# A change to a kernel

A Trainium2 kernel in raw Bass for eight cores. Each change is traced through the code before it is run; then its result is given, and at the end why.

## The inputs

From the reference program:

~~~python
kernel_name = 'mk_seq_postln_d1_jaxref_1024_e854fa'
def setup_inputs(seed: int = 0):
    np.random.seed(seed)
    _w = jnp.asarray
    def _L0_attn_setup():
        import jax, jax.numpy as jnp
        import numpy as np
        B, S, D = (2, 2048, 1024)
        H = 16
        HD = D // H
        def _rope_tables(seq_len, head_dim, dtype):
            pos = jnp.arange(seq_len, dtype=dtype)
            inv = jnp.power(10000.0, -2.0 * jnp.arange(head_dim // 2, dtype=dtype) / head_dim)
            ang = pos[:, None] * inv[None, :]
            cos_pos = jnp.repeat(jnp.cos(ang), 2, axis=-1)
            sin_pos = jnp.repeat(jnp.sin(ang), 2, axis=-1)
            return (cos_pos, sin_pos)
        def _rotate_half_interleaved(x):
            x2 = jnp.stack([-x[..., 1::2], x[..., 0::2]], axis=-1)
            return x2.reshape(x.shape)
        key = jax.random.key(seed)
        ks = jax.random.split(key, 4)
        scale = 1.0 / np.sqrt(D)
        return {'hidden_states': jax.random.normal(ks[0], (B, S, D), jnp.float32), 'Wq': jax.random.normal(ks[1], (D, D), jnp.float32) * scale, 'bq': jnp.zeros((D,), jnp.float32), 'Wk': jax.random.normal(ks[2], (D, D), jnp.float32) * scale, 'bk': jnp.zeros((D,), jnp.float32), 'Wv': jax.random.normal(ks[3], (D, D), jnp.float32) * scale, 'bv': jnp.zeros((D,), jnp.float32)}
    _L0_attn_in = _L0_attn_setup()
    def _L0_ffn_setup():
        import jax, jax.numpy as jnp
        import numpy as np
        DIM = 1024
        def _reference_tuple_inner(x, W_r, W_k, W_v, mu_r, mu_k):
            B, T, C = x.shape
            x_prev = jnp.concatenate([jnp.zeros((B, 1, C), x.dtype), x[:, :-1, :]], axis=1)
            xr = mu_r * x + (1.0 - mu_r) * x_prev
            xk = mu_k * x + (1.0 - mu_k) * x_prev
            r = jax.nn.sigmoid(jnp.einsum('btc,dc->btd', xr, W_r))
            k = jnp.einsum('btc,dc->btd', xk, W_k)
            k_act = jnp.square(jax.nn.relu(k))
            out = r * jnp.einsum('btc,dc->btd', k_act, W_v)
            new_state = x[:, -1, :]
            return (out, new_state)
        key = jax.random.key(seed)
        ks = jax.random.split(key, 6)
        B, T, C = (8, 2048, DIM)
        x = jax.random.normal(ks[0], (B, T, C), dtype=jnp.float32)
        s = 1.0 / np.sqrt(C)
        W_r = jax.random.uniform(ks[1], (C, C), jnp.float32, -s, s)
        W_k = jax.random.uniform(ks[2], (C, C), jnp.float32, -s, s)
        W_v = jax.random.uniform(ks[3], (C, C), jnp.float32, -s, s)
        mu_r = jax.random.uniform(ks[4], (C,), jnp.float32)
        mu_k = jax.random.uniform(ks[5], (C,), jnp.float32)
        return {'x': x, 'W_r': W_r, 'W_k': W_k, 'W_v': W_v, 'mu_r': mu_r, 'mu_k': mu_k}
    _L0_ffn_in = _L0_ffn_setup()
    _d = {
        "L0_attn_hidden_states": _L0_attn_in["hidden_states"],
        "L0_attn_Wq": _L0_attn_in["Wq"],
        "L0_attn_bq": _L0_attn_in["bq"],
        "L0_attn_Wk": _L0_attn_in["Wk"],
        "L0_attn_bk": _L0_attn_in["bk"],
        "L0_attn_Wv": _L0_attn_in["Wv"],
        "L0_attn_bv": _L0_attn_in["bv"],
        "L0_ffn_W_r": _L0_ffn_in["W_r"],
        "L0_ffn_W_k": _L0_ffn_in["W_k"],
        "L0_ffn_W_v": _L0_ffn_in["W_v"],
        "L0_ffn_mu_r": _L0_ffn_in["mu_r"],
        "L0_ffn_mu_k": _L0_ffn_in["mu_k"],
    }
    _x0 = _d["L0_attn_hidden_states"]
    _d["L0_attn_hidden_states"] = jax.random.normal(jax.random.fold_in(jax.random.key(seed), 1), (2, 8192, 1024), dtype=_x0.dtype)
    del _x0
    return _d
~~~

## The kernel

This version passes the check below. Parts that the changes do not touch are left out, as marked.

~~~python
# ... lines 1 to 3 stand in the diff
import concourse.bass as bass
import concourse.mybir as mybir
from concourse.bass_utils import run_bass_kernel_spmd
F32 = mybir.dt.float32
BF16 = mybir.dt.bfloat16
AF = mybir.ActivationFunctionType
ALU = mybir.AluOpType
AX = mybir.AxisListType
BF = ml_dtypes.bfloat16
NCORE = 8
SWAP = [i ^ 1 for i in range(32)]
class Cfg:
    def __init__(self, S=8192, OWN=2048):
# ... lines 17 to 19 left out
        self.NCC = 8
        self.HP = 8
        self.FRAME = OWN + 1
        self.NSUB = OWN // 128 + 1
# ... lines 24 to 29 stand in the diff
    u = 0
    while u < nunit:
        n = 2 - u % 5 if u % 5 < 2 else 5 - u % 5
        n = min(n, (u // per_hp + 1) * per_hp - u)
        out.append((u, n))
        u += n
    return out
LAG = 5
# ... lines 38 to 54 stand in the diff
    if hp == cfg.HP - 1:
        sums.append((gaps[-1] + 4, 2 * cfg.NQT))
    plan = {}
    done = 0
    t = 0
# ... lines 60 to 68 stand in the diff
            t += 1
            continue
        for part in range(use[2]):
# ... lines 72 to 75 left out
        if use[0] == "G1":
# ... lines 77 to 79 left out
    assert not (stream or boundary or sums), (hp, stream, boundary, sums)
    return plan
def build_program(cfg):
    nc = bass.Bass("TRN2", target_bir_lowering=False)
    S, D, HP, NCC = cfg.S, cfg.D, cfg.HP, cfg.NCC
    OWN, FRAME = cfg.OWN, cfg.FRAME
    KT, KC, NSUB, NQT = cfg.KT, cfg.KC, cfg.NSUB, cfg.NQT
    di = lambda n, sh, dt=F32: nc.dram_tensor(n, sh, dt, kind="ExternalInput").ap()
    x_own_d = di("x_own", [FRAME, D])
    x_t_d = di("x_t", [KT, 128, NCC * 512])
    wq_d = di("wq", [D, D]); wk_d = di("wk", [D, D]); wv_d = di("wv", [D, D])
    wrt_d = di("wrt", [D, D]); wk2t_d = di("wk2t", [D, D]); wv2t_d = di("wv2t", [D, D])
    bq_d = di("bq_t", [128, HP]); bk_d = di("bk_t", [128, HP])
    bv_d = di("bv_b", [128, D])
    mur_d = di("mur_t", [128, NCC]); muk_d = di("muk_t", [128, NCC])
    cs_d = di("cs", [KT, 128, 1024], BF16)
# ... lines 96 to 101 left out
    xT_sp = nc.dram_tensor("xT_spill", [KT, 128, NCC * 512], BF16).ap()
# ... lines 103 to 105 left out
    def sem(n):
        return es.enter_context(nc.semaphore(n))
# ... lines 108 to 116 left out
    sel_sb = sbt(es, "sel_sb", [128, KT, 32], BF16)
# ... lines 118 to 125 left out
    wv_sb = [sbt(esw, f"wv_sb{i}", [128, NCC * 512], BF16) for i in range(2)]
    xb = [sbt(esw, f"xb{i}", [128, NCC * 512], BF16) for i in range(3)]
# ... lines 128 to 139 left out
    wk_sb = [sbt(esq, f"wk_sb{i}", [128, NCC * 128], BF16) for i in range(2)]
    wq_sb = [sbt(esq, f"wq_sb{i}", [128, NCC * 128], BF16) for i in range(2)]
    bvb_sb = sbt(esq, "bvb_sb", [128, D], F32)
    cs_sb = [sbt(esq, f"cs_sb{i}", [128, 1024], BF16) for i in range(2)]
    kpre = [sbt(esq, f"kpre{i}", [128, 512], BF16) for i in range(2)]
# ... lines 145 to 149 left out
    ksq = [sbt(esq, f"ksq{i}", [128, 512], BF16) for i in range(4)]
    qsq = [sbt(esq, f"qsq{i}", [128, 512], BF16) for i in range(4)]
    qbsq = sbt(esq, "qbsq", [128, 1], BF16)
# ... lines 153 to 158 left out
    psa_v = [pst(esa, f"psa_v{i}", [128, 512]) for i in range(4)]
    psa_n = pst(esa, "psa_n", [128, 512])
# ... lines 161 to 168 left out
    a_cast = sem("a_cast")
# ... lines 170 to 172 left out
    a_vfull = sem("a_vfull")
    a_vfree = sem("a_vfree")
# ... lines 175 to 177 left out
    a_qsq = sem("a_qsq")
    a_nfull = sem("a_nfull")
    a_nfree = sem("a_nfree")
    a_msq = sem("a_msq")
    a_root = sem("a_root")
    a_mneg = sem("a_mneg")
# ... lines 184 to 189 stand in the diff
        KQ.append(("K", kt))
        if kt < NQT:
            KQ.append(("Q", kt))
    KQ.append(("QB", 0))
    def rope(dve, pre, n, kind, cs, out):
        w = 1 if kind == "QB" else 512
        o = 511 if kind == "QB" else 0
# ... lines 197 to 209 left out
    def add_q(dve, b, qt):
        for h in range(2):
            for half in range(2):
                r = dve.tensor_tensor(
                    qd[b][h][half * 64:half * 64 + 64, qt * 512:(qt + 1) * 512],
# ... lines 215 to 236 left out
    with nc.Block("phA") as blkA:
        @blkA.sync
        def _(sp):
            for dst, src in ((bq_sb, bq_d), (bk_sb, bk_d), (mur_sb, mur_d), (muk_sb, muk_d),
                             (ident32_sb, ident32_d), (sel_sb, sel_d), (ones_sb, ones_d),
                             (maskprev_sb, maskprev_d), (epsv_sb, epsv_d)):
                sp.dma_start(out=dst[tuple([slice(None)] * len(src.shape))],
                             in_=src).then_inc(a_const, 16)
            def load(kt):
                for e in range(2):
                    n = 2 * kt + e
                    if n >= 4:
                        sp.wait_ge(a_cast, n - 3)
                    sp.dma_start(out=xf[n % 4][:, :], in_=x_t_d[kt, :, e * 2048:(e + 1) * 2048]
                                 ).then_inc(a_xin[n % 4], 16)
                if kt >= 2:
                    sp.wait_ge(a_rope, KQ.index(("Q" if kt - 2 < NQT else "K", kt - 2)) + 1)
                sp.dma_start(out=cs_sb[kt % 2][:, :], in_=cs_d[kt, :, :]
                             ).then_inc(a_cs[kt % 2], 16)
            load(0)
            sp.dma_start(out=bvb_sb[:, :], in_=bv_d).then_inc(a_const, 16)
# ... lines 258 to 261 left out
        def _(pool):
            pool.dma_start(out=wk_sb[0].rearrange("p (c m) -> p c m", m=128),
                           in_=wk_d[:, 0:128].rearrange("(c p) m -> p c m", p=128)
                           ).then_inc(a_wk, 16)
            pool.dma_start(out=wv_sb[0].rearrange("p (c m) -> p c m", m=512),
                           in_=wv_d[:, 0:512].rearrange("(c p) m -> p c m", p=128)
                           ).then_inc(a_wv, 16)
            pool.dma_start(out=wq_sb[0].rearrange("p (c m) -> p c m", m=128),
                           in_=wq_d[:, 0:128].rearrange("(c p) m -> p c m", p=128)
# ... lines 271 to 275 left out
            for n, (kind, kt) in enumerate(KQ):
                pool.wait_ge(a_kpre, n + 1)
                if kind == "K":
                    if kt >= 4:
                        pool.wait_ge(a_nfree, kt // 4)
                    pool.tensor_tensor(ksq[kt % 4][:, :], kpre[kt % 2][:, :], kpre[kt % 2][:, :],
                                       ALU.mult).then_inc(a_ksq, 1)
                elif kind == "Q":
                    pool.tensor_tensor(qsq[kt][:, :], qpre[kt % 2][:, :], qpre[kt % 2][:, :],
                                       ALU.mult).then_inc(a_qsq, 1)
# ... lines 286 to 294 stand in the diff
                                       [:, b, :, :]).then_inc(a_vsp[g % 2], 16)
                if kind == "K" and kt == 6:
# ... lines 297 to 302 stand in the diff
                kind, kt = KQ[n]
                if n >= 2:
                    pe.wait_ge(a_kpre, n - 1)
                w = wk_sb[0] if kind == "K" else wq_sb[0]
                for cc in range(NCC):
                    if kind == "QB":
                        r = pe.matmul(psa_k[n % 2][:, 0:1], w[:, cc * 128:(cc + 1) * 128],
                                      xb[(KT - 1) % 3][:, cc * 512 + 511:cc * 512 + 512],
                                      start=(cc == 0), stop=(cc == NCC - 1))
                    else:
                        r = pe.matmul(psa_k[n % 2][:, :], w[:, cc * 128:(cc + 1) * 128],
                                      xb[kt % 3][:, cc * 512:(cc + 1) * 512],
                                      start=(cc == 0), stop=(cc == NCC - 1))
                r.then_inc(a_kfull, 1)
            def k_norms(g):
                pe.wait_ge(a_ksq, 4 * g + 4)
                if g > 0:
                    pe.wait_ge(a_nfree, g)
                for i in range(4):
# ... lines 322 to 363 stand in the diff
                         ).then_inc(a_nfull, 1)
            pe.wait_ge(a_mneg, 1)
            pe.matmul(psa_n[:, 0:1], ones_sb[:, :], mneg_bf[:, 0:1], start=True, stop=True
                      ).then_inc(a_nfull, 1)
        @blkA.scalar
        def _(act):
            act.wait_ge(a_const, 16 * 10)
            n = 0
            def evict():
                kind, kt = KQ[n]
                act.wait_ge(a_kfull, n + 1)
                if kind == "K" and kt >= 2:
                    act.wait_ge(a_rope, KQ.index(("K", kt - 2)) + 1)
                    act.wait_ge(a_ksq, kt - 1)
                elif kind == "Q" and kt >= 2:
                    act.wait_ge(a_rope, KQ.index(("Q", kt - 2)) + 1)
                    act.wait_ge(a_qsq, kt - 1)
                if kind == "QB":
                    act.activation(qbpre[:, :], psa_k[n % 2][:, 0:1], AF.Identity,
                                   bias=bq_sb[:, 0:1], scale=1.0).then_inc(a_kpre, 1)
                else:
                    pre, bias = ((kpre, bk_sb) if kind == "K" else (qpre, bq_sb))
                    act.activation(pre[kt % 2][:, :], psa_k[n % 2][:, :], AF.Identity,
                                   bias=bias[:, 0:1], scale=1.0).then_inc(a_kpre, 1)
            def cast(kt):
                for e in range(2):
                    m = 2 * kt + e
                    act.wait_ge(a_xin[m % 4], 16 * (m // 4 + 1))
                    if kt >= 3 and e == 0:
                        act.wait_ge(a_vfull, 4 * (kt - 2))
                        act.wait_ge(a_kfull, KQ.index(("Q" if kt - 3 < NQT else "K", kt - 3)) + 1)
                    act.copy(xb[kt % 3][:, e * 2048:(e + 1) * 2048], xf[m % 4][:, :]
                             ).then_inc(a_cast, 1)
# ... lines 397 to 410 left out
        def _(dve):
# ... lines 412 to 415 left out
            def rotate():
                kind, kt = KQ[n]
                dve.wait_ge(a_kpre, n + 1)
                if kind != "QB":
                    dve.wait_ge(a_cs[kt % 2], 16 * (kt // 2 + 1))
                pre = {"K": kpre[kt % 2], "Q": qpre[kt % 2], "QB": qbpre}[kind]
                rope(dve, pre, 0, kind, cs_sb[(KT - 1 if kind == "QB" else kt) % 2], None)
                if kind == "K":
                    add_k(dve, 0, kt).then_inc(a_rope, 1)
                elif kind == "Q":
                    add_q(dve, 0, kt).then_inc(a_rope, 1)
                else:
                    add_qb(dve, 0).then_inc(a_rope, 1)
                dve.drain()
            def v_evict(kt, c4):
                m = 4 * kt + c4
                g = kt // 4
                dve.wait_ge(a_vfull, m + 1)
                if kt % 4 == 0 and c4 == 0 and g >= 2:
                    dve.wait_ge(a_vsp[g % 2], 32 * (g // 2))
                ps = psa_v[c4].rearrange("p (b h d) -> p b h d", b=4, h=2)
                bb = bvb_sb[:, 0:512].rearrange("p (b h d) -> p b h d", b=4, h=2)
                dve.tensor_tensor(v5[:, :, c4 * 16 + kt, :, 0:64], ps[:, 0:2], bb[:, 0:2],
                                  ALU.add)
                dve.tensor_tensor(vsa5[g % 2][:, :, c4, kt % 4, :, 0:64], ps[:, 2:4], bb[:, 2:4],
                                  ALU.add).then_inc(a_vfree, 1)
# ... lines 442 to 448 stand in the diff
                        rotate()
                        n += 1
                if kt < NQT:
                    rotate()
                    n += 1
                if kt % 4 == 1 and kt > 4:
# ... lines 455 to 467 stand in the diff
            guard_negative(dve).then_inc(a_mneg, 1)
            dve.wait_ge(a_nfull, 7)
            dve.tensor_copy(mhat_sb[:, 0:1], psa_n[:, 0:1])
# ... lines 471 to 480 left out
    ps_s = pst(esb, "ps_s", [128, 5 * 512])
    ps_x = pst(esb, "ps_x", [128, 512])
# ... lines 483 to 489 stand in the diff
    b_cs = [sem(f"b_cs{i}") for i in range(2)]
    b_vin = [sem(f"b_vin{i}") for i in range(2)]
    b_vsp = [sem(f"b_vsp{i}") for i in range(2)]
    b_vst = sem("b_vst")
# ... lines 494 to 500 left out
    b_jfull = sem("b_jfull")
    b_jfree = sem("b_jfree")
    b_pre = sem("b_pre")
    b_rope = sem("b_rope")
    b_ksq = sem("b_ksq")
    b_qsq = sem("b_qsq")
# ... lines 507 to 509 left out
    b_mhat = sem("b_mhat")
# ... lines 511 to 514 left out
    UPH = NQT * 2 * KC
    NU = HP * UPH
    NSEG = HP * NQT * 2
    GROUPS = exp_groups(NU, UPH)
    GROUP_OF = [g for g, (u, k) in enumerate(GROUPS) for _ in range(k)]
    SLOTS = [[u - hp * UPH for u in range(hp * UPH, (hp + 1) * UPH) if u % 5 == 1]
             for hp in range(HP)]
# ... lines 522 to 524 left out
    def gaps(hp):
        return [0 if hp == 0 and m == 0 else
                min(t for t, u in enumerate(SLOTS[hp])
                    if GROUP_OF[hp * UPH + u] > last_values(hp * 2 * NQT + m - 1))
                for m in range(2 * NQT)]
    PLAN = [side_work(hp, cfg, SLOTS[hp], gaps(hp)) for hp in range(HP)]
    def slot_of(g):
        u = GROUPS[g][0] + GROUPS[g][1] - 1
        hp = u // UPH
        if u - hp * UPH in SLOTS[hp]:
            return hp, SLOTS[hp].index(u - hp * UPH)
        return None
    VALUES = [[] for _ in range(len(GROUPS) + 1)]
    for v in range(NU):
        seg = v // KC
        g = GROUP_OF[v + LAG] if v + LAG < NU else len(GROUPS)
# ... lines 541 to 550 stand in the diff
            kind, i, part, parts = PLAN[hp][t]
            if part == parts - 1:
# ... lines 553 to 564 stand in the diff
            return JUSE[hp, "Q", kt]
        return JUSE[hp, "V" if hp < 4 else "K", kt]
# ... lines 567 to 595 stand in the diff
                sp.dma_start(out=v4[:, hp % 2, :, :],
                             in_=v_sp[hp].rearrange("p c (k x) -> p (c k) x", x=130)
                             ).then_inc(b_vin[hp % 2], 16)
            for hp in range(HP - 1):
# ... lines 600 to 603 left out
                if hp + 1 == 4:
                    load_v(4)
# ... lines 606 to 623 stand in the diff
                pool.dma_start(out=wq_sb[hp % 2].rearrange("p (c m) -> p c m", m=128),
                               in_=wq_d[:, hp * 128:(hp + 1) * 128]
                               .rearrange("(c p) m -> p c m", p=128)).then_inc(b_w[hp % 2], 16)
            def store_ctx(m):
                hp, qt = m // NQT, m % NQT
                pool.wait_ge(b_ctxn, 2 * (m + 1))
                pool.dma_start(
                    out=ctx_sp[1 + qt * 512:1 + (qt + 1) * 512, hp * 128:(hp + 1) * 128]
# ... lines 632 to 634 left out
            def load_ffw(w_d, bufs):
                for i in range(2):
# ... lines 637 to 643 stand in the diff
                    pool.wait_ge(b_jfull, JUSE[3, "V", KT - 1])
                    load_ffw(wrt_d, wv_sb)
# ... lines 646 to 652 stand in the diff
                for t in sorted(PLAN[hp]):
# ... lines 654 to 670 stand in the diff
                        if hp > 0:
                            pool.wait_ge(b_mhat, hp)
                        pool.tensor_tensor(qsq[i][:, :], qpre[i % 2][:, :], qpre[i % 2][:, :],
                                           ALU.mult).then_inc(b_qsq, 1)
                    elif kind == "QB":
                        pre += 1
# ... lines 677 to 685 stand in the diff
                            in_=vsb[g % 2].rearrange("p (t m) -> p t m", t=4)
                        ).then_inc(b_vsp[g % 2], 16)
                    elif kind == "T":
                        seg = hp * 2 * NQT + i - 2
                        if seg % 2 == 1:
                            store_ctx(seg // 2)
                    elif kind == "BP":
# ... lines 693 to 698 left out
            store_ctx(HP * NQT - 1)
        @blkB.tensor
        def _(pe):
            def scores(u):
                hp, seg, w = u // UPH, u // KC, u % KC
                qt, h = (seg // 2) % NQT, seg % 2
# ... lines 705 to 707 left out
                pe.matmul(ps_s[:, bank * 512:(bank + 1) * 512],
                          kd[hp % 2][h][row:row + 64, (w // 2) * 128:(w // 2 + 1) * 128],
                          qd[hp % 2][h][row:row + 64, qt * 512:(qt + 1) * 512],
                          start=True, stop=True).then_inc(b_qk, 1)
            def values(u, last):
# ... lines 713 to 721 left out
                for half in (1 - last, last):
# ... lines 723 to 729 left out
            juse = 0
            def take_j():
# ... lines 732 to 744 stand in the diff
                                      xt, start=st, stop=en)
                    elif kind == "Q":
                        r = pe.matmul(ps_j[:, :], wq_sb[(hp + 1) % 2][:, cc * 128:(cc + 1) * 128],
                                      xt, start=st, stop=en)
                    elif kind == "QB":
                        r = pe.matmul(ps_j[:, 0:1],
                                      wq_sb[(hp + 1) % 2][:, cc * 128:(cc + 1) * 128],
                                      xt[:, 511:512], start=st, stop=en)
                    else:
                        r = pe.matmul(ps_j[:, :], xt[:, hp * 128:(hp + 1) * 128],
                                      wv_sb[1][:, cc * 512:(cc + 1) * 512], start=st, stop=en)
# ... lines 756 to 764 left out
            def norms(hp, kind, i):
                if kind == "N":
                    pe.wait_ge(b_ksq, hp * KT + 4 * i + 4)
                    for m in range(4):
                        r = pe.matmul(ps_j[0:32, :], sel_sb[:, 4 * i + m, :], ksq[m][:, :],
                                      start=(m == 0), stop=(m == 3))
                else:
                    pe.wait_ge(b_qsq, (hp + 1) * (NQT + 1))
                    for qt in range(NQT):
                        pe.matmul(ps_j[0:32, :], sel_sb[:, qt, :], qsq[qt][:, :],
                                  start=(qt == 0), stop=False)
# ... lines 776 to 803 left out
            for g, (u, k) in enumerate(GROUPS):
                for m in range(u, u + k):
                    scores(m)
                if slot_of(g) is not None and slot_of(g)[1] in PLAN[u // UPH]:
# ... lines 808 to 823 left out
                    if part == parts - 1:
                        r.then_inc(b_jfull, 1)
# ... lines 826 to 831 left out
            ctx_transposes(NSEG - 1).then_inc(b_jfull, 1)
        @blkB.scalar
        def _(act):
            for g, (u, k) in enumerate(GROUPS):
                hp = u // UPH
                if u % UPH == 0 and hp > 0:
                    act.wait_ge(b_mhat, hp)
# ... lines 839 to 842 left out
                if hp + 1 < HP and u <= AT[hp, "G1"] + 6 < u + k:
                    act.wait_ge(b_msq, hp + 1)
                    guard_root(act).then_inc(b_root, 1)
                if u <= AT[hp, "BS"] + 2 < u + k:
                    act.wait_ge(b_jfull, JUSE[hp, "BS", 0])
# ... lines 848 to 852 left out
        def _(dve):
# ... lines 854 to 860 left out
            def normalize(seg):
# ... lines 862 to 868 left out
                    ctxn[m % 2].rearrange("p (s d) -> p s d", s=4)[:, :, h * 64:h * 64 + 64],
                    ps[:, :, 0:64], rl_sb[:, :].unsqueeze(2).to_broadcast([128, 4, 64]), ALU.mult
# ... lines 871 to 878 stand in the diff
                                      None, ALU.add).then_inc(b_jfree, 1)
# ... lines 880 to 898 stand in the diff
                        ps_j.rearrange("p (t h d) -> p t h d", t=4, h=2),
                        bvb_sb[:, 512:1024].rearrange("p (t h d) -> p t h d", t=4, h=2),
                        ALU.add).then_inc(b_jfree, 1)
                    dve.drain().then_inc(b_vst, 1)
                elif kind == "N":
                    dve.reduce_max(nrm_sb[:, i:i + 1], ps_j[0:32, :], axis=AX.X
                                   ).then_inc(b_jfree, 1)
                elif kind == "QN":
# ... lines 907 to 910 left out
                elif kind == "G1":
                    guard_products(dve, ps_j).then_inc(b_jfree, 1)
                    dve.drain().then_inc(b_msq, 1)
                elif kind == "G2":
                    dve.tensor_copy(mhat_sb[:, hp + 1:hp + 2], ps_j[:, 0:1]
                                    ).then_inc(b_jfree, 1)
                    dve.drain().then_inc(b_mhat, 1)
                elif kind == "BP":
# ... lines 919 to 926 left out
                    r.then_inc(b_jfree, 1)
                    dve.drain().then_inc(b_bnd, 1)
# ... lines 929 to 935 stand in the diff
                rope(dve, pre, 0, kind, cs_sb[n % 2], None)
            def rotated(hp, kind, i):
                add = {"K": add_k, "Q": add_q, "QB": add_qb}[kind]
                if kind == "QB":
                    add_qb(dve, (hp + 1) % 2).then_inc(b_rope, 1)
                else:
                    add(dve, (hp + 1) % 2, i).then_inc(b_rope, 1)
# ... lines 943 to 952 left out
            for g in range(len(GROUPS)):
                if slot_of(g) is not None:
                    hp, t = slot_of(g)
                    kind, i = last_part(hp, t - 2)
                    if kind in ("K", "Q", "QB"):
                        rotated(hp, kind, i)
                    elif kind == "G1":
# ... lines 960 to 962 left out
                    if kind in ("K", "Q", "QB"):
                        products(hp, kind, i)
                    kind, i = last_part(hp, t)
                    if kind is not None:
                        juse += 1
                        if kind != "BS":
                            dve.wait_ge(b_jfull, juse)
# ... lines 970 to 974 left out
            dve.wait_ge(b_jfull, juse + 1)
# ... lines 976 to 1020 left out
    NT = NQT
    def block(s):
        return xbd[0:1, :] if s == 0 else x1n[(s - 1) % 12][:, :]
    with nc.Block("phC") as blkC:
        @blkC.sync
        def _(sp):
            for i in range(2):
                sp.wait_ge(b_csp[i], 16 * HP * NQT // 2)
            sp.wait_ge(b_bout, 32 * HP)
            def load(s):
                if s >= 2:
                    sp.wait_ge(c_add, s - 1)
                row, n = (0, 1) if s == 0 else (1 + (s - 1) * 128, 128)
                if s > 12:
                    m = s - 13
                    sp.wait_ge(c_out[m % 4], 16 * (m // 4 + 1))
                sp.dma_start(out=xo[s % 2][0:n, :], in_=x_own_d[row:row + n, :]
                             ).then_inc(c_xo[s % 2], 16)
                sp.dma_start(out=block(s), in_=ctx_sp[row:row + n, :]).then_inc(c_cg[s % 2], 16)
            def store(m):
                sp.wait_ge(c_y, m + 1)
# ... lines 1042 to 1051 left out
            for i in range(4):
                sp.wait_ge(c_out[i], 16 * NT)
        @blkC.tensor
        def _(pe):
# ... lines 1056 to 1115 left out
        def _(act):
# ... lines 1117 to 1181 left out
        def _(pool):
# ... lines 1183 to 1220 left out
        def _(dve):
# ... lines 1222 to 1280 left out
def _host_constants(cfg):
    S, HD = cfg.S, 64
# ... lines 1283 to 1293 left out
def make_in_maps(cfg, x, Wq, bq, Wk, bk, Wv, bv, W_r, W_k2, W_v2, mu_r, mu_k,
                 ncores=NCORE):
    cos, sin, ident32, sel, ones_row = _host_constants(cfg)
    HP = cfg.HP
# ... lines 1298 to 1334 left out
def kernel(L0_attn_hidden_states, L0_attn_Wq, L0_attn_bq, L0_attn_Wk,
           L0_attn_bk, L0_attn_Wv, L0_attn_bv, L0_ffn_W_r, L0_ffn_W_k,
           L0_ffn_W_v, L0_ffn_mu_r, L0_ffn_mu_k):
    cfg = Cfg()
# ... lines 1339 to 1354 left out
~~~

## The check

Each version is built for the chip and then run in the instruction-level simulator with its race detector on. The run must end, and the outputs must be finite and agree with the reference within bounds. A version can fail by a data race, a semaphore race, a deadlock, NaN or inf, wrong values, a read of memory that it has not written, or a refusal by the build. The simulator fills memory that was never written with NaN and refuses most reads of bytes that still belong to an earlier tile.

## Change 1, to the kernel above

~~~diff
--- before.py
+++ after.py
@@ -1,3 +1,4 @@
+import itertools
 import numpy as np
 import ml_dtypes
 from contextlib import ExitStack
@@ -24,6 +25,8 @@
         self.KT = S // 512
         self.KC = S // 128
         self.NQT = OWN // 512
+        first = [self.KT - 3, self.KT - 2, self.KT - 1, self.KT - 4] + list(range(self.KT - 4))
+        self.ORDER = [first] + [list(range(self.KT)) for _ in range(self.HP - 2)]
         self.DT = [(o, min(512, self.FRAME - o)) for o in range(1, self.FRAME, 512)]
 def exp_groups(nunit, per_hp):
     out = []
@@ -38,17 +41,18 @@
 def side_work(hp, cfg, slots, gaps):
     stream = []
     if hp + 1 < cfg.HP:
-        for kt in range(cfg.KT):
+        for p, kt in enumerate(cfg.ORDER[hp]):
             stream.append(("K", kt, 2))
             if hp < 4:
                 stream.append(("V", kt, 2))
             if kt < cfg.NQT:
                 stream.append(("Q", kt, 2))
-            if kt % 4 == 1 and kt > 4:
-                stream.append(("N", kt // 4 - 1, 1))
-        stream += [("QB", 0, 1), ("N", cfg.KT // 4 - 1, 1), ("QN", 0, 1), ("G1", 0, 1)]
+            if kt == cfg.KT - 1:
+                stream.append(("QB", 0, 1))
+            if p % 4 == 1 and p > 4:
+                stream.append(("N", p // 4 - 1, 1))
+        stream += [("N", cfg.KT // 4 - 1, 1), ("QN", 0, 1), ("G1", 0, 1)]
     total = sum(n for _, _, n in stream)
-    first = 5 if hp == 0 else 0
     last = len(slots) - 9
     boundary = [("BS", 0, 4), ("BP", 0, 4)]
     sums = [(gaps[m], m) for m in range(2 * cfg.NQT) if hp > 0 or m > 1]
@@ -60,9 +64,9 @@
     while t < len(slots):
         if sums and t >= sums[0][0]:
             use = ("T", sums.pop(0)[1], 1)
-        elif boundary and t >= ((0, 5) if hp == 0 else (30, 38))[2 - len(boundary)]:
+        elif boundary and t >= (30, 38)[2 - len(boundary)]:
             use = boundary.pop(0)
-        elif stream and t >= first and done * (last - first) <= (t - first) * total:
+        elif stream and done * last <= t * total:
             use = stream.pop(0)
             done += use[2]
         else:
@@ -184,6 +188,7 @@
     a_ones = sem("a_ones")
     a_vsp = [sem(f"a_vsp{i}") for i in range(2)]
     a_qz = sem("a_qz")
+    b_w = [sem(f"b_w{i}") for i in range(2)]
     CONST_N = 11
     KQ = []
     for kt in range(KT):
@@ -286,9 +291,9 @@
                 else:
                     pool.tensor_tensor(qbsq[:, :], qbpre[:, :], qbpre[:, :], ALU.mult
                                        ).then_inc(a_qsq, 1)
-                if kind == "K" and kt % 4 == 3:
-                    g = kt // 4
-                    pool.wait_ge(a_vfree, 4 * (kt + 1))
+                if kind == "QB" or (kind == "K" and kt % 4 == 3 and kt < KT - 1):
+                    g = kt // 4 if kind == "K" else KT // 4 - 1
+                    pool.wait_ge(a_vfree, 16 * (g + 1))
                     for b in range(2):
                         pool.dma_start(out=v_sp[2 + b, :, :, g * 520:(g + 1) * 520],
                                        in_=vsa[g % 2].rearrange("p (b c m) -> p b c m", b=2, c=4)
@@ -297,6 +302,10 @@
                     pool.dma_start(out=wv_sb[1].rearrange("p (c m) -> p c m", m=512),
                                    in_=wv_d[:, 512:1024].rearrange("(c p) m -> p c m", p=128)
                                    ).then_inc(a_wv1, 16)
+                    for dst, src in ((wk_sb, wk_d), (wq_sb, wq_d)):
+                        pool.dma_start(out=dst[1].rearrange("p (c m) -> p c m", m=128),
+                                       in_=src[:, 128:256].rearrange("(c p) m -> p c m", p=128)
+                                       ).then_inc(b_w[1], 16)
         @blkA.tensor
         def _(pe):
             def kq_proj(n):
@@ -322,42 +331,52 @@
                     r = pe.matmul(psa_n[0:32, :], sel_sb[:, 4 * g + i, :], ksq[i][:, :],
                                   start=(i == 0), stop=(i == 3))
                 r.then_inc(a_nfull, 1)
+            def v_proj(kt, c4):
+                m = 4 * kt + c4
+                if m >= 4:
+                    pe.wait_ge(a_vfree, m - 3)
+                for cc in range(NCC):
+                    r = pe.matmul(psa_v[c4][:, :],
+                                  xb[kt % 3][:, cc * 512 + c4 * 128:cc * 512 + c4 * 128 + 128],
+                                  wv_sb[0][:, cc * 512:(cc + 1) * 512],
+                                  start=(cc == 0), stop=(cc == NCC - 1))
+                r.then_inc(a_vfull, 1)
+            def q_norms():
+                pe.wait_ge(a_qsq, NQT + 1)
+                pe.wait_ge(a_nfree, 4)
+                for qt in range(NQT):
+                    pe.matmul(psa_n[0:32, :], sel_sb[:, qt, :], qsq[qt][:, :],
+                              start=(qt == 0), stop=False)
+                pe.matmul(psa_n[0:32, 0:1], sel_sb[:, NQT, :], qbsq[:, :], start=False, stop=True
+                          ).then_inc(a_nfull, 1)
             pe.wait_ge(a_const, 16 * 10)
             pe.wait_ge(a_wk, 16)
             n = 0
-            for kt in range(KT):
+            for kt in range(KT - 1):
                 pe.wait_ge(a_cast, 2 * (kt + 1))
                 kq_proj(n)
                 n += 1
                 if kt == 0:
                     pe.wait_ge(a_wv, 16)
                 for c4 in range(4):
-                    m = 4 * kt + c4
-                    if m >= 4:
-                        pe.wait_ge(a_vfree, m - 3)
-                    for cc in range(NCC):
-                        r = pe.matmul(psa_v[c4][:, :],
-                                      xb[kt % 3][:, cc * 512 + c4 * 128:cc * 512 + c4 * 128 + 128],
-                                      wv_sb[0][:, cc * 512:(cc + 1) * 512],
-                                      start=(cc == 0), stop=(cc == NCC - 1))
-                    r.then_inc(a_vfull, 1)
+                    v_proj(kt, c4)
                 if kt < NQT:
                     if kt == 0:
                         pe.wait_ge(a_wq, 16)
                     kq_proj(n)
                     n += 1
-                if kt == KT - 1:
-                    kq_proj(n)
                 if kt % 4 == 1 and kt > 4:
                     k_norms(kt // 4 - 1)
+            kt = KT - 1
+            pe.wait_ge(a_cast, 2 * (kt + 1))
+            kq_proj(n)
+            kq_proj(n + 1)
+            v_proj(kt, 0)
+            v_proj(kt, 1)
             k_norms(3)
-            pe.wait_ge(a_qsq, NQT + 1)
-            pe.wait_ge(a_nfree, 4)
-            for qt in range(NQT):
-                pe.matmul(psa_n[0:32, :], sel_sb[:, qt, :], qsq[qt][:, :],
-                          start=(qt == 0), stop=False)
-            pe.matmul(psa_n[0:32, 0:1], sel_sb[:, NQT, :], qbsq[:, :], start=False, stop=True
-                      ).then_inc(a_nfull, 1)
+            v_proj(kt, 2)
+            q_norms()
+            v_proj(kt, 3)
             pe.wait_ge(a_nfree, 5)
             pe.transpose(psa_n[0:1, 0:32], nrm_sb[:, 5:6], ident32_sb[0:32, 0:32])
             pe.transpose(psa_n[0:1, 32:64], nrm_sb[:, 4:5], ident32_sb[0:32, 0:32]
@@ -442,7 +461,7 @@
             def norm_max(i):
                 dve.wait_ge(a_nfull, i + 1)
                 dve.reduce_max(nrm_sb[:, i:i + 1], psa_n[0:32, :], axis=AX.X)
-            for kt in range(KT):
+            for kt in range(KT - 1):
                 for c4 in range(4):
                     v_evict(kt, c4)
                     if c4 == 1:
@@ -455,13 +474,20 @@
                     dve.wait_ge(a_nfull, kt // 4)
                     dve.reduce_max(nrm_sb[:, kt // 4 - 1:kt // 4], psa_n[0:32, :], axis=AX.X
                                    ).then_inc(a_nfree, 1)
+            kt = KT - 1
+            v_evict(kt, 0)
             rotate()
+            n += 1
+            v_evict(kt, 1)
             dve.wait_ge(a_nfull, 4)
             dve.reduce_max(nrm_sb[:, 3:4], psa_n[0:32, :], axis=AX.X)
             dve.drain()
             dve.reduce_max(nrm_sb[:, 5:6], nrm_sb[:, 0:4], axis=AX.X).then_inc(a_nfree, 1)
+            v_evict(kt, 2)
             dve.wait_ge(a_nfull, 5)
             dve.reduce_max(nrm_sb[:, 4:5], psa_n[0:32, :], axis=AX.X).then_inc(a_nfree, 1)
+            rotate()
+            v_evict(kt, 3)
             dve.wait_ge(a_nfull, 6)
             guard_products(dve, psa_n).then_inc(a_msq, 1)
             dve.wait_ge(a_root, 1)
@@ -483,7 +509,6 @@
     ps_y = pst(esb, "ps_y", [128, 512])
     ps_j = pst(esb, "ps_j", [128, 512])
     vsb5 = [v.rearrange("p (b k h d) -> p b k h d", b=4, k=4, h=2) for v in vsb]
-    b_w = [sem(f"b_w{i}") for i in range(2)]
     b_xin = [sem(f"b_xin{i}") for i in range(3)]
     b_xin0 = [sem(f"b_xin0{i}") for i in range(3)]
     b_spill = [sem(f"b_spill{i}") for i in range(3)]
@@ -541,10 +566,16 @@
         VALUES[max(g, last_values(seg - 1) + 2) if seg > 0 else g].append(v)
     def v_at(c):
         return (c % 4) * 16 + c // 4
-    def tiles_rotated(n):
-        return sum(1 + (m % KT < NQT) + (m % KT == KT - 1) for m in range(n + 1))
+    def x_tile(n):
+        return cfg.ORDER[n // KT][n % KT]
+    def place(hp, kt):
+        return hp * KT + cfg.ORDER[hp].index(kt)
+    def x_buf(n):
+        return (n + 1) % 3
     JUSE = {}
     AT = {}
+    ROTATED = [0] * ((HP - 1) * KT)
+    QSQ = {}
     uses = 0
     for hp in range(HP):
         for t in sorted(PLAN[hp]):
@@ -553,12 +584,22 @@
                 uses += 1
                 JUSE[hp, kind, i] = uses
                 AT[hp, kind] = hp * UPH + SLOTS[hp][t]
+                if kind in ("K", "Q", "QB"):
+                    ROTATED[place(hp, KT - 1 if kind == "QB" else i)] += 1
+                if kind in ("Q", "QB"):
+                    QSQ[hp, kind, i] = len(QSQ) + 1
+    ROTATED = list(itertools.accumulate(ROTATED))
+    def projected(hp):
+        return max(JUSE[hp, kind, i] for p, kind, i in JUSE
+                   if p == hp and kind in ("K", "Q", "QB"))
     def x_landed(n):
-        first = 0 if n < KT else KT
-        return ((b_xin0 if n < KT else b_xin)[n % 3],
+        first = 3 if n < KT else KT
+        return ((b_xin0 if n < KT else b_xin)[x_buf(n)],
                 16 * sum(m % 3 == n % 3 for m in range(first, n + 1)))
+    def spilled(n):
+        return b_spill[x_buf(n)], 16 * (n // 3 + 1)
     def tile_used(n):
-        hp, kt = n // KT, n % KT
+        hp, kt = n // KT, x_tile(n)
         if kt == KT - 1:
             return JUSE[hp, "QB", 0]
         if kt < NQT:
@@ -567,29 +608,30 @@
     with nc.Block("phB") as blkB:
         @blkB.sync
         def _(sp):
-            for i in range(2):
-                sp.wait_ge(a_vsp[i], 64)
-            NT = (HP - 1) * KT
             def load(n):
                 if n >= KT:
                     sp.wait_ge(b_jfull, tile_used(n - 3))
                     if n < KT + 3:
-                        sp.wait_ge(b_spill[n % 3], 16 * ((n - 3) // 3 + 1))
+                        sp.wait_ge(*spilled(n - 3))
                     if n < 2 * KT:
-                        sp.wait_ge(b_spill[n % KT % 3], 16 * (n % KT // 3 + 1))
-                    sp.dma_start(out=xb[n % 3][:, :], in_=xT_sp[n % KT, :, :]
-                                 ).then_inc(b_xin[n % 3], 16)
+                        sp.wait_ge(*spilled(place(0, x_tile(n))))
+                    sp.dma_start(out=xb[x_buf(n)][:, :], in_=xT_sp[x_tile(n), :, :]
+                                 ).then_inc(b_xin[x_buf(n)], 16)
                 if n >= 2:
-                    sp.wait_ge(b_rope, tiles_rotated(n - 2))
-                sp.dma_start(out=cs_sb[n % 2][:, :], in_=cs_d[n % KT, :, :]
+                    sp.wait_ge(b_rope, ROTATED[n - 2])
+                sp.dma_start(out=cs_sb[n % 2][:, :], in_=cs_d[x_tile(n), :, :]
                              ).then_inc(b_cs[n % 2], 16)
                 if n < KT:
-                    sp.wait_ge(*x_landed(n))
-                    sp.dma_start(out=xT_sp[n, :, :], in_=xb[n % 3][:, :]
-                                 ).then_inc(b_spill[n % 3], 16)
+                    if n >= 3:
+                        sp.wait_ge(*x_landed(n))
+                    sp.dma_start(out=xT_sp[x_tile(n), :, :], in_=xb[x_buf(n)][:, :]
+                                 ).then_inc(b_spill[x_buf(n)], 16)
             def load_v(hp):
                 sp.wait_ge(b_ctx, 2 * (hp - 1) * 2 * NQT)
                 sp.wait_ge(b_bnd, hp - 1)
+                if hp == 2:
+                    for i in range(2):
+                        sp.wait_ge(a_vsp[i], 64)
                 if hp >= 4:
                     for i in range(2):
                         sp.wait_ge(b_vsp[i], 16 * 2 * 4)
@@ -606,18 +648,15 @@
         @blkB.gpsimd
         def _(pool):
             def load_x(n):
-                if n >= 3:
-                    pool.wait_ge(b_jfull, tile_used(n - 3))
-                    pool.wait_ge(b_spill[n % 3], 16 * (n // 3))
-                pool.dma_start(out=xb[n % 3][:, :], in_=x_t_d[n, :, :]).then_inc(b_xin0[n % 3], 16)
-            for n in range(3):
-                load_x(n)
+                pool.wait_ge(b_jfull, tile_used(n - 3))
+                pool.wait_ge(*spilled(n - 3))
+                pool.dma_start(out=xb[x_buf(n)][:, :], in_=x_t_d[x_tile(n), :, :]
+                               ).then_inc(b_xin0[x_buf(n)], 16)
             for b in range(2):
                 pool.memset(vsb5[b][:, :, :, :, 64:65], 1.0).then_inc(b_ones, 1)
             def load_w(hp):
-                if hp >= 2:
-                    if hp > 2:
-                        pool.wait_ge(b_jfull, JUSE[hp - 3, "QB", 0])
+                if hp > 2:
+                    pool.wait_ge(b_jfull, projected(hp - 3))
                 pool.dma_start(out=wk_sb[hp % 2].rearrange("p (c m) -> p c m", m=128),
                                in_=wk_d[:, hp * 128:(hp + 1) * 128]
                                .rearrange("(c p) m -> p c m", p=128)).then_inc(b_w[hp % 2], 16)
@@ -637,7 +676,6 @@
                     pool.dma_start(out=bufs[i][:, 0:4 * D].rearrange("p (c m) -> p c m", m=D),
                                    in_=w_d[i * 512:(i + 1) * 512, :]
                                    .rearrange("(c p) m -> p c m", p=128)).then_inc(b_ffw, 16)
-            load_w(1)
             pre = 0
             for hp in range(HP):
                 if hp == 5:
@@ -646,7 +684,7 @@
                 elif hp == 6:
                     load_ffw(wv2t_d, wv2_sb)
                 elif hp == 7:
-                    pool.wait_ge(b_jfull, JUSE[6, "QB", 0])
+                    pool.wait_ge(b_jfull, projected(6))
                     load_ffw(wk2t_d, xb)
                 if 1 <= hp < HP - 1:
                     load_w(hp + 1)
@@ -654,17 +692,18 @@
                     kind, i, part, parts = PLAN[hp][t]
                     if part < parts - 1:
                         continue
-                    n = hp * KT + i
                     if kind == "K":
+                        n = place(hp, i)
+                        p = n % KT
+                        if 3 <= n + 2 < KT:
+                            load_x(n + 2)
                         pre += 1
                         pool.wait_ge(b_pre, pre)
                         if n >= 4:
-                            pool.wait_ge(b_mhat, hp) if i < 4 else pool.wait_ge(
-                                b_jfull, JUSE[hp, "N", i // 4 - 1])
-                        pool.tensor_tensor(ksq[i % 4][:, :], kpre[n % 2][:, :],
+                            pool.wait_ge(b_mhat, hp) if p < 4 else pool.wait_ge(
+                                b_jfull, JUSE[hp, "N", p // 4 - 1])
+                        pool.tensor_tensor(ksq[p % 4][:, :], kpre[n % 2][:, :],
                                            kpre[n % 2][:, :], ALU.mult).then_inc(b_ksq, 1)
-                        if 3 <= n + 2 < KT:
-                            load_x(n + 2)
                     elif kind == "Q":
                         pre += 1
                         pool.wait_ge(b_pre, pre)
@@ -677,9 +716,9 @@
                         pool.wait_ge(b_pre, pre)
                         pool.tensor_tensor(qbsq[:, :], qbpre[:, :], qbpre[:, :], ALU.mult
                                            ).then_inc(b_qsq, 1)
-                    elif kind == "V" and i % 4 == 3:
-                        g = hp * 4 + i // 4
-                        pool.wait_ge(b_vst, hp * KT + i + 1)
+                    elif kind == "V" and place(hp, i) % 4 == 3:
+                        g = place(hp, i) // 4
+                        pool.wait_ge(b_vst, place(hp, i) + 1)
                         pool.dma_start(
                             out=v_sp[4:8, :, hp, (i // 4) * 520:(i // 4 + 1) * 520]
                             .rearrange("t p m -> p t m"),
@@ -732,13 +771,14 @@
                 if juse > 0:
                     pe.wait_ge(b_jfree, juse)
             def project(hp, kind, kt, part, parts):
-                n = hp * KT + (KT - 1 if kind == "QB" else kt)
+                n = place(hp, KT - 1 if kind == "QB" else kt)
                 if kind == "K" and part == 0:
-                    pe.wait_ge(*x_landed(n))
-                    if kt == 0:
+                    if n >= 3:
+                        pe.wait_ge(*x_landed(n))
+                    if n % KT == 0:
                         pe.wait_ge(b_w[(hp + 1) % 2], 32 * (hp // 2 + 1))
                 for cc in range(part * NCC // parts, (part + 1) * NCC // parts):
-                    xt = xb[n % 3][:, cc * 512:(cc + 1) * 512]
+                    xt = xb[x_buf(n)][:, cc * 512:(cc + 1) * 512]
                     st, en = (cc == 0), (cc == NCC - 1)
                     if kind == "K":
                         r = pe.matmul(ps_j[:, :], wk_sb[(hp + 1) % 2][:, cc * 128:(cc + 1) * 128],
@@ -871,8 +911,8 @@
                 ).then_inc(b_jfree, 1)
                 dve.drain().then_inc(b_ctxn, 1)
             def read_bank(hp, kind, i):
-                n = hp * KT + i
                 if kind == "K":
+                    n = place(hp, i)
                     if n >= 2:
                         dve.wait_ge(b_ksq, n - 1)
                     dve.tensor_scalar(kpre[n % 2][:, :], ps_j[:, :], bk_sb[:, hp + 1:hp + 2],
@@ -880,19 +920,20 @@
                     dve.drain().then_inc(b_pre, 1)
                 elif kind == "Q":
                     if hp * NQT + i >= 2:
-                        dve.wait_ge(b_qsq, hp * (NQT + 1) + i - 1 - (i < 2))
+                        dve.wait_ge(b_qsq, QSQ[(hp, "Q", i - 2) if i >= 2 else
+                                               (hp - 1, "Q", i + NQT - 2)])
                     dve.tensor_scalar(qpre[i % 2][:, :], ps_j[:, :], bq_sb[:, hp + 1:hp + 2],
                                       None, ALU.add).then_inc(b_jfree, 1)
                     dve.drain().then_inc(b_pre, 1)
                 elif kind == "QB":
                     if hp > 0:
-                        dve.wait_ge(b_qsq, hp * (NQT + 1))
+                        dve.wait_ge(b_qsq, QSQ[hp - 1, "QB", 0])
                     dve.tensor_scalar(qbpre[:, :], ps_j[:, 0:1], bq_sb[:, hp + 1:hp + 2],
                                       None, ALU.add).then_inc(b_jfree, 1)
                     dve.drain().then_inc(b_pre, 1)
                 elif kind == "V":
-                    g = hp * 4 + i // 4
-                    if i % 4 == 0 and g >= 2:
+                    g = place(hp, i) // 4
+                    if place(hp, i) % 4 == 0 and g >= 2:
                         dve.wait_ge(b_vsp[g % 2], 16 * (g // 2))
                     dve.tensor_tensor(
                         vsb5[g % 2][:, :, i % 4, :, 0:64],
@@ -929,7 +970,7 @@
                 elif kind == "T":
                     normalize(hp * 2 * NQT + i - 2)
             def products(hp, kind, i):
-                n = hp * KT + (KT - 1 if kind == "QB" else i)
+                n = place(hp, KT - 1 if kind == "QB" else i)
                 if kind == "K":
                     dve.wait_ge(b_cs[n % 2], 16 * (n // 2 + 1))
                 pre = {"K": kpre[n % 2], "Q": qpre[i % 2], "QB": qbpre}[kind]
~~~

### Trace

1. Hunks in order:
   - Imports: `itertools`.
   - `Cfg.ORDER`: first head pair in order 13,14,15,12,0..11, six more natural.
   - `side_work`: stream by place `p`, `QB` right after tile 15, `first` gone, boundary at slots 30/38 for all.
   - `b_w` is created earlier. Phase A Pool: last `v_sp` store moves to `QB`, and `wk_sb[1]`, `wq_sb[1]` are loaded at K6.
   - Phase A PE and DVE tails are reordered (`psa_v`, `psa_n`, `psa_k`).
   - New `x_tile`, `place`, `x_buf`, `ROTATED`, `QSQ`, `projected`, `spilled`.
   - SP: the `a_vsp` wait moves into `load_v(2)`. Pool: first three x loads and `load_w(1)` go; `load_x` moves ahead of the square.
   - PE `project`, DVE `read_bank` and `products` index by place.

2. Plan capacity. KT=16, NQT=4, UPH=512. Head pair 0 has slots u=1,6,..,511, so 103 and `last`=94. Stream parts: K 32, V 32, Q 8, QB 1, N 4, QN 1, G1 1 = 79. Adding 8 boundary and 6 sums gives 93, plus whatever the unprinted G1 follow-up adds. Pairs 1 to 3 already carried 79+8+8 under this same rate with `first`=0, so pair 0 is lighter. The assertion has room.

3. Phase A tail, PE against DVE. KQ index: K15=19, QB=20; both loops leave n=19 after kt=14.
   - PE: K15, QB, V0, V1, `k_norms(3)`, V2, `q_norms`, V3. QB waits `a_kpre`>=19, which frees `psa_k[0]`. V0..V3 need `a_vfree` 57..60, all met by tile 14 evictions and V0's predecessors.
   - DVE: V0, rotate K15 (`a_kpre` 20), V1, `a_nfull` 4. `k_norms(3)` needs `a_ksq` 16 and `a_nfree` 3; DVE gave the third at kt=13, and Pool's K15 square needs the same 3.
   - Then `a_nfree` 4 releases `q_norms`; V2 at m=62 was issued before it, matching DVE order. `a_nfull` 5, `a_nfree` 5, rotate QB (`a_kpre` 21), V3, then `a_nfull` 6 from the transposes, which wait only for `a_nfree` 5. No cycle.

4. Does Pool now store `vsa` before tile 15 is complete? At QB, g=3 and `pool.wait_ge(a_vfree, 16 * (g + 1))` is 64, reached by `v_evict(15,3)`. Nothing DVE needs before that comes from Pool after it: the fifth `a_qsq` precedes the store. Closed. `a_vsp[0]` and `[1]` each end at 64.

5. Weights. `wk_sb[1]`, `wq_sb[1]` are not read in phase A (`w = wk_sb[0] ... else wq_sb[0]`). Two transfers give `b_w[1]`=32, and pair 0 waits 32*(0//2+1)=32 at `n % KT == 0`. `load_w(3)` waits `projected(0)`, the largest of K/Q/QB. That matters: in pair 0 QB is no longer last, and K11 is. `load_ffw(wk2t_d, xb)` uses `projected(6)` likewise. Sound.

6. Are the kept x tiles in the right buffers? Phase A puts 13 in xb[1], 14 in xb[2], 15 in xb[0]. `x_buf(0..2)`=1,2,0. Order agrees, and both halves of each were cast. Waits are skipped only for n<3; the original also began overwriting `xb` in phase B without a wait, so it relied on the block boundary between the phases.

7. x loads. Pool's K iterations at n=1..13 issue `load_x(3..15)`. n=3 waits `tile_used(0)`=V13 and `spilled(0)`=`b_spill[1]`>=16; buffer 1 matches. n=5 replaces tile 15 and waits for QB, which follows V15. n=6 waits V12 and `b_spill[1]`>=32. `x_landed(6)` counts m=3,6: 32 on `b_xin0[1]`. Right.
   SP n=16: tile 0, buffer 2, waits V9 (place 13), spilled(13), spilled(place 4). `b_xin` counts from 16. The last, n=111, waits `tile_used(108)`: pair 6, tile 12, K. Good.
   Semaphore ambiguity: spill n+3 cannot start before spill n arrives, because `load_x(n+3)` waits on it.

8. Question: can Pool stall pair 0, whose place 4 now has a Q? Pool at place 4 waits `JUSE[0,"N",0]`, issued after K1,V1,Q1 (place 5). K at place 5 needs `b_ksq`>=4, N0 needs `b_ksq`>=4, and Q0, Q1 have no `b_qsq` wait (`hp*NQT+i >= 2` false). The x tile for place 5 came from Pool at place 3; place 6's was issued before the stall, since `load_x` now precedes the square's waits. N0 therefore issues, and Q2 waits Q0's square only later. No deadlock.
   Sums meanwhile normalise at most ctx index 0 in that stretch.

9. Counts. `QSQ` in pair 0: QB=1, Q0..Q3=2..5; Q2 waits 2, Q3 waits 3. Pair 1: Q0 waits Q2's 4, Q1 waits 5, QB waits 1. QN waits 5*(hp+1). All follow Pool's order.
   `ROTATED` in pair 0 is 1,2,4,5,7,...; the cs load at n=4 overwrites cs_sb[0] after 4 rotations, which includes QB reading tile 15's table at place 2. Middle: n=6 waits ROTATED[4]=7, which includes Q0. Correct.

10. Rope overlap: QB's last part at t, products t+1, add t+2; K12's last part is t+2 at the earliest, its products t+3. Within one slot the add comes first. No clash.

11. V blocks. Places 0..3 are tiles 13,14,15,12, filling `i % 4` slots 1,2,3,0 of vsb[0]. The store at place 3 uses `i // 4`=3 after `b_vst`>=4. Places 4..7 hold tiles 0..3 in vsb[1]. Complete and correctly placed. Norm groups use `p % 4` in ksq and feed a max over rows; tile order should not alter it.

12. `a_vsp` moved. `v_sp[2]`, `v_sp[3]` are first read by `load_v(2)` and `load_v(3)`, after the wait in `load_v(2)` on SP. Could a phase B buffer reuse `vsa` bytes while its last store runs? The old wait held only SP and what follows `b_cs`; Pool's memset of `vsb5` and the first ACT outputs were never behind it. The allocation of `vsa` is unprinted, so this is a residual risk. The `a_wv1` wait before V at slot 3 is also unprinted.

13. Boundary at 30/38 in pair 0: `load_v(2)` still waits `b_bnd`>=1, raised by pair 0, and `AT[0,"BS"]` is derived from the plan. Spacing equals the other pairs. Fine.

14. No fault was found. The riskiest new access is the unguarded read of `xb` for places 0..2; `x_buf(n)` gives the right tile, and the first overwrite is held by `tile_used(n - 3)` and `spilled(n - 3)`. The forecast is a pass, with a data race over `vsa` as the remaining doubt.

Verdict before the run: it passes the check (chance of passing: 82 in 100).

### Result

The version passed the check. It also gave the right result on a Trainium2 chip.

## Why change 1 passed

A near version deadlocked:

~~~text
DeadlockException: Deadlock detected!
simulate(): machine quiescent with 5 timeline(s) still parked — deadlock:
  Core 0: PE waits for PL, PL waits for DVE, DVE waits for PE.
  Core 0: PE is stuck at I-1020 (EventSemaphore, just before kernel.py:348): a_qsq (Sem120) is 4 and must be >= 5. PL I-224 (TensorTensor, kernel.py:292) would add 1, but comes 4 instructions after I-220, where PL is stuck.
  Core 0: PL is stuck at I-220 (EventSemaphore, just before kernel.py:298): a_vfree (Sem116) is 63 and must be >= 64. DVE I-1673 (TensorTensor, kernel.py:459) would add 1, but comes 15 instructions after I-1658, where DVE is stuck.
[cut]
~~~

From that version to this one:

~~~diff
--- before.py
+++ after.py
@@ -292,7 +292,7 @@
                     pool.tensor_tensor(qbsq[:, :], qbpre[:, :], qbpre[:, :], ALU.mult
                                        ).then_inc(a_qsq, 1)
-                if kind == "K" and kt % 4 == 3:
-                    g = kt // 4
-                    pool.wait_ge(a_vfree, 4 * (kt + 1))
+                if kind == "QB" or (kind == "K" and kt % 4 == 3 and kt < KT - 1):
+                    g = kt // 4 if kind == "K" else KT // 4 - 1
+                    pool.wait_ge(a_vfree, 16 * (g + 1))
                     for b in range(2):
                         pool.dma_start(out=v_sp[2 + b, :, :, g * 520:(g + 1) * 520],
~~~

The easiest place to break was the end of phase A. DVE now evicts V3 of tile 15 only after `dve.wait_ge(a_nfull, 5)` and the QB rotate. PE raises that fifth `a_nfull` in `q_norms`, behind `pe.wait_ge(a_qsq, NQT + 1)`, which is 5. Pool gives the fifth `a_qsq` with the QB square. The last `v_sp` store needs `a_vfree` 64, so on Pool's in-order stream it must stand behind that square. `if kind == "QB" or (kind == "K" and kt % 4 == 3 and kt < KT - 1)` puts it there; g is then 3 and the count is still 64.

The near version kept the store at K15. Pool stopped at I-220 with `a_vfree` 63 of 64, four instructions before I-224, the QB square. PE stopped with `a_qsq` 4 of 5. DVE stopped at I-1658, 15 instructions before the eviction that gives 64; the shown part of the message does not print its wait, but the first wait in its stream after V2, which gave 63, is `a_nfull` 5, and PE was parked ahead of the `q_norms` matmuls that raise it. The cycle is PE, Pool, DVE.

In the kernel before the change the K15 store was safe because `for kt in range(KT)` evicted all four V blocks of tile 15 before DVE waited for `a_nfull` 4 or 5. The deciding rule comes from the code and the message: a wait blocks every later instruction of its engine.

The trace in hindsight. The forecast was right. Step 4 decided it: "the fifth a_qsq precedes the store" is the ordering whose absence deadlocked the near version, and step 3 laid out the PE and DVE orders around it. The recount agrees: K15 at index 19, `a_vfree` 64, 79 stream parts and 93 with boundary and sums, `ROTATED` 1, 2, 4, 5, 7, `QSQ` 1 to 5. Step 12's doubt about `vsa` bytes rested on unprinted allocations; the race detector found nothing, and the separate chip run gave right values. Step 8's remark on sums, the slot order in step 10 and the `a_wv1` wait in step 12 also rested partly on left-out lines. Step 14 named the `xb` reads as riskiest; the near version broke at step 4's place instead.

To carry over. When evictions on one engine are moved behind a norm wait, follow each engine's in-order stream in turn: a store that waits for the last eviction must come after the square that the norm matmul needs if both are in one engine's stream, even when its semaphore count is unchanged.
